# A change to a kernel

A Trainium2 kernel in raw Bass. Each change is traced through the code before it is run; then its result is given, and at the end why.

## The inputs

From the reference program:

~~~python
kernel_name = 'mk_xattn_ffn_d1_seqx_r8_f188b9'
~~~

The reference program's inputs, by name, type and shape:

~~~text
x: float32 [8, 128, 256]
ctx_2048: float32 [8, 128, 256]
L0_xattn_time_decay: float32 [256]
L0_xattn_time_first: float32 [256]
L0_ffn_norm_w: float32 [256]
L0_ffn_gate_w: float32 [32, 256]
L0_ffn_w13: float32 [32, 256, 256]
L0_ffn_w2: float32 [32, 128, 256]
L0_ffn_shared_gate_w: float32 [256, 128]
L0_ffn_shared_up_w: float32 [256, 128]
L0_ffn_shared_down_w: float32 [128, 256]
~~~

## The kernel

This version passes the check below. Parts that the changes do not touch are left out, as marked.

~~~python
import concourse.bass as bass
from concourse import mybir
from contextlib import ExitStack
F32 = mybir.dt.float32
BF16 = mybir.dt.bfloat16
I32 = mybir.dt.int32
U32 = mybir.dt.uint32
ALU = mybir.AluOpType
ACT = mybir.ActivationFunctionType
AX = mybir.AxisListType
P = 128
B, T, C = 8, 128, 256
E, K, F = 32, 4, 128
CAP = 2 * B * T * K // E
HC = C // P
MORE = 3 * P // 2
ROWS_E = B * T
LN_EPS, RMS_EPS = 1e-5, 1e-6
EXP_LN = 6
PICKS = B * T * K
RW = C + 2 * K
TAG, PICK = C, C + K
OUTSIDE = 16384
U_MAX = 60.0
SUMS_DVE = B // 2
DIAG_FROM = 6
FIRST = 2
W2L = 4
W13L = 8
EARLY = 7
REST_AT = (6, 10)
RMS_MEAN = (1.0 + RMS_EPS) ** -0.5
XB = 6
ZROWS = 4
ZEXP = 8
BITS = 16
PAIRS = E // 2 - 1
EARLY_OUT = 2 + 3 * (PAIRS - 1)
ALL_YO = 3 * PAIRS + 2
def xattn_moe(nc, x, ctx_in, time_decay, time_first, norm_w, gate_w, w13, w2, sh_gate, sh_up, sh_down, out):
    ctx = ExitStack()
    with ctx:
        def sb(name, shape, dt=F32):
            return ctx.enter_context(nc.sbuf_tensor(name, shape, dt))
        def sem(name):
            return ctx.enter_context(nc.semaphore(name))
        rows_in = nc.dram_tensor("rows_in", (E * ROWS_E, RW), F32, kind="Internal").ap()
        rows_out = nc.dram_tensor("rows_out", (PICKS, C), F32, kind="Internal").ap()
        last_rows = nc.dram_tensor("last_rows", (E, C), F32, kind="Internal").ap()
# ... lines 50 to 87 left out
        inv_top = sb("inv_top", [P, HC])
        top = sb("top", [P, HC])
        decay = sb("decay", [P, 2, HC, T])
        gw = sb("gw", [E, C])
# ... lines 92 to 96 left out
        ln_ve1 = sb("ln_ve1", [P, B])
        eps2 = sb("eps2", [P, 2])
        nws = sb("nws", [P, HC])
        rstd1 = sb("rstd1", [P, B])
        nb1 = sb("nb1", [P, B])
        ek = sb("ek", [P, 2, C])
        ekv = sb("ekv", [P, 2, C])
        S = sb("S", [P, 2, 2, HC, T])
        ND = sb("ND", [P, 2, 2, HC, T])
        ln_den = sb("ln_den", [P, 2, HC, T])
        R0 = sb("R0", [P, 2, HC, T])
        DR = sb("DR", [P, 2, HC, T])
        R = sb("R", [P, 2, HC, T])
        Y = sb("Y", [P, 2, HC, T])
        st2 = sb("st2", [P, 2, 6])
        mv2 = sb("mv2", [P, 2, 2])
        ve2 = sb("ve2", [P, 2, 2])
        ln_ve2 = sb("ln_ve2", [P, 2, 2])
        rs2 = sb("rs2", [P, 2, 2])
        one_rs2 = sb("one_rs2", [P, 2, 1])
        nm2 = sb("nm2", [P, 2, 1])
        nb2 = sb("nb2", [P, 2, 2])
        n_row = sb("n_row", [P, B, RW])
        hT = sb("hT", [P, B, HC, T])
        act_s = sb("act_s", [P, B // 4, 2 * T])
        top8 = sb("top8", [P, B, 8])
        picks = sb("picks", [P, B, 16], I32)
        ew = sb("ew", [P, B, K])
        esum = sb("esum", [P, B])
        rsum = sb("rsum", [P, B])
        onehot = sb("onehot", [P, 2, K, E], BF16)
        earlier = sb("earlier", [P, 2, K, E], BF16)
# ... lines 129 to 145 left out
        G = [w13_all[:, E - 4 * (k + 1):E - 4 * k].rearrange("p e h a f -> p (e h a f)").rearrange("p (b c) -> p b c", b=B)
# ... lines 147 to 149 left out
        bank = [ctx.enter_context(nc.psum_tensor(f"bank{i}", [P, 512], F32)) for i in range(8)]
        XT = [bank[j][:, :].rearrange("p (a h t) -> p a h t", a=2, h=HC) for j in range(2)]
        YT = [bank[2 + j][:, 0:C] for j in range(2)]
        NT = [bank[4 + j][:, 0:C].rearrange("p (h t) -> p h t", h=HC) for j in range(2)]
        LG = bank[6][:, 0:E]
        PO = bank[7][:, 0:E]
        TOT = bank[7][:, 128:128 + E]
        GWT = bank[7][:, 320:320 + HC * E].rearrange("p (h e) -> p h e", h=HC)
        TOPT = bank[7][0:1, 384:384 + P]
        COLT = bank[7][:, 256:256 + 3 * HC]
        FX = [bank[j][:, :].rearrange("p (h s) -> p h s", h=HC) for j in range(2)]
        FG = [bank[2 + j][:, :].rearrange("p (a s) -> p a s", a=2) for j in range(2)]
        SG = [bank[q][:, :].rearrange("p (a s) -> p a s", a=2) for q in (3, 2)]
        FT = [bank[q][:, 0:C] for q in (6, 7, 0, 1)]
        FY = [bank[4 + j][:, :].rearrange("p (a c) -> p a c", a=2) for j in range(2)]
        names = """colT_ready cols6_done x0_in x1_in v0_in v1_in col_in gw_in sh_in sdn_in zero_set consts ident_set tri_set
            st1_done mv1_done low_done ln_ve1_done rstd1_done nb1_done decay_e tf_clamped cols_done decay_done gwT_ready gwT_done
            ek_ready ekv_ready xt_ready col0_done scan_done nd_done ln_ready r0_ready dr_done recip_done y_ready x1_ready st2_done
            mv2_done ve2_done ln_ve2_done rs2_done nm2_done one_rs2_done nb2_done n_ready base_ready nt_ready hT_ready lg_ready
            top_ready idx_done expert_ready expo_done ew_ready esum_done rsum_done w_pick_done same_done same_w_done w_done diag_done onehot_done earlier_done
            pos_ready odd_done mirror_done mirrored_done extras_done pair_done crowd_done picked_done slot_v_done slot_ready own_done owned_done pick_ready fits_done last_all_done last_set slot_max_done topT_ready slot_top_done overflow_done fixed pickno_ready
            sh_g sh_s sh_a tot_ready big_done bit_set halves_done beyond_done sh_y sh_b f_xt f_x f_g f_s f_a f_y f_z f_yo filled_done tail_part res_ready tile_summed tile_ready""".split()
        s = {n: sem(n) for n in names}
        scattered = [sem(f"scattered{r}") for r in range(K)]
        w13_in = [sem(f"w13_in{g}") for g in range(W13L)]
        w2_in = [sem(f"w2_in{g}") for g in range(W2L)]
        xg_in = [sem(f"xg_in{q}") for q in range(XB)]
        row_out = [sem(f"row_out{r}") for r in range(3)]
        gathered = [sem(f"gathered{r}") for r in range(K - 2)]
        third_gathered = [sem(f"third_gathered{h}") for h in range(2)]
        last_gathered = [sem(f"last_gathered{c}") for c in range(B - SUMS_DVE)]
        last_stored = [sem(f"last_stored{m}") for m in range(2)]
        zeroed = [sem(f"zeroed{a}") for a in range(2)]
        last_in = sem("last_in")
# ... lines 184 to 186 left out
        def expert(i):
            return E - 1 - i
        def main(e):
            return e % 2
        def extra(e):
            return 1 - e % 2
        def run(stages):
            for n in range(min(lag for lag, _ in stages), B + max(lag for lag, _ in stages)):
                for lag, stage in stages:
                    if 0 <= n - lag < B:
                        stage(n - lag, (n - lag) % 2)
        def first_of(m):
            return 2 * m + 1
        def second_of(m):
            return 2 * m + 2
        def store_last(queue, m):
            lo, hi = (E // 2, E) if m == 0 else (0, E // 2)
            for o in range(2):
                p, a = (P - 1, 1) if o == 0 else (0, 0)
                queue.dma_start(last_rows[lo:hi].rearrange("(g m o) c -> g m o c", g=1, o=2)[:, :, o, :],
                                w13_all[p:p + 1, lo + o:hi:2, a].rearrange("p e a f -> p e (a f)")).then_inc(last_stored[m], 16)
        block = ctx.enter_context(nc.Block())
        @block.sync
        def _(sp):
# ... lines 211 to 219 left out
            def load_w13(g):
                sp.dma_start(w13_all[:, E - (g + 1) * n:E - g * n].rearrange("p e h a f -> p (e h) (a f)"),
                             w13[E - (g + 1) * n:E - g * n].rearrange("e (h p) f -> p (e h) f", p=P)).then_inc(w13_in[g], 16)
            def load_w2(g):
                sp.dma_start(w2_all[:, E - (g + 1) * m:E - g * m, :],
                             w2[E - (g + 1) * m:E - g * m].rearrange("e p c -> p e c"))\
                    .then_inc(w2_in[g], 16)
# ... lines 227 to 229 left out
            for a in range(2):
                for o, lo in ((0, a * zn), (1, (ROWS_E - (a + 1) * P) // ZROWS)):
                    for m in range(0, E // 2, ZEXP):
                        sp.dma_start(zv[lo:lo + zn, m:m + ZEXP, o, :],
                                     zeros[0:P:ZROWS, :].unsqueeze(1).to_broadcast([zn, ZEXP, ZROWS * RW]))\
                            .then_inc(zeroed[a], 16)
            sp.dma_start(sgu[:, :, 0, :], sh_gate.rearrange("(h p) f -> p h f", p=P)).then_inc(s["sh_in"], 16)
# ... lines 237 to 242 left out
            def load_rows(i):
                first = expert(i) * ROWS_E + expert(i) % 2 * (ROWS_E - CAP)
                sp.dma_start(xg[i % XB][:, :, :], rows_in[first:first + CAP, :].rearrange("(a p) c -> p a c", p=P))\
                    .then_inc(xg_in[i % XB], 16)
# ... lines 247 to 291 left out
        def _(pool):
            pool.memset(zeros, 0.0).then_inc(s["zero_set"], 1)
            pool.memset(ident[:, :], 0.0).then_inc(s["ident_set"], 1)
            pool.memset(tri[:, :], 1.0).then_inc(s["tri_set"], 1)
            pool.memset(eps2[:, 0:1], LN_EPS).then_inc(s["consts"], 1)
            pool.memset(eps2[:, 1:2], LN_EPS * RMS_EPS / (1.0 + RMS_EPS)).then_inc(s["consts"], 1)
            pool.memset(ones[:, :], 1.0).then_inc(s["consts"], 1)
            pool.memset(earlier[:, 0], 0.0).then_inc(s["consts"], 1)
# ... lines 300 to 317 left out
            for i in range(4):
                odd = bit[:, :].rearrange("p (g o n) -> p g o n", o=2, n=1 << i)[:, :, 1, :]
                pool.wait_ge(s["bit_set"], i + 1)
                pool.tensor_scalar(odd, odd, float(1 << (1 << i)), None, ALU.mult).then_inc(s["bit_set"], 1)
            def scatter(b, ranks):
                if b == 0:
                    pool.wait_ge(zeroed[0], 16 * E // ZEXP)
                if b == 1:
                    pool.wait_ge(zeroed[1], 16 * E // ZEXP)
                pool.wait_ge(s["n_ready"], b + 1)
                pool.wait_ge(s["slot_ready"], b + 1)
                for k in ranks:
                    pool.indirect_dma_start(rows_in, bass.IndirectOffsetOnAxis(ap=slot_all[:, b, k:k + 1], axis=0),
                                            n_row[:, b, :], None)\
                        .then_inc(scattered[k], 16)
# ... lines 333 to 339 left out
            def scatter_out(e, a, settled):
                pool.indirect_dma_start(rows_out, bass.IndirectOffsetOnAxis(ap=pick_idx[:, e, a:a + 1], axis=0),
                                        yo[e][:, a, :], None, bounds_check=PICKS - 1, oob_is_err=False)\
                    .then_inc(settled, 16)
            pool.sem_inc(s["fixed"], 1)
            def single_out(i, asked, yo_count, settled):
                pool.wait_ge(s["pick_ready"], asked)
                pool.wait_ge(s["f_yo"], yo_count)
                scatter_out(expert(i), main(expert(i)), settled)
                scatter_out(expert(i), extra(expert(i)), settled)
# ... lines 350 to 364 left out
            with pool.If(flag != 0):
# ... lines 366 to 373 left out
                for m in range(B * K):
                    pool.tensor_copy(last_idx[:, 0:1], last_all[:, m:m + 1]).then_inc(s["last_set"], 1)
                    pool.tensor_copy(last_idx[:, 1:2], late_all[:, m:m + 1]).then_inc(s["last_set"], 1)
                    pool.wait_ge(s["last_set"], 2 * m + 2)
                    pool.indirect_dma_start(late_row[:, :], None, last_rows,
                                            bass.IndirectOffsetOnAxis(ap=last_idx[:, 0:1], axis=0),
                                            bounds_check=E - 1, oob_is_err=False).then_inc(last_in, 16)
                    pool.wait_ge(last_in, 16 * (m + 1))
                    pool.indirect_dma_start(rows_out, bass.IndirectOffsetOnAxis(ap=last_idx[:, 1:2], axis=0),
                                            late_row[:, :], None, bounds_check=PICKS - 1, oob_is_err=False)\
                        .then_inc(late_out, 16)
                    pool.wait_ge(late_out, 16 * (PAIRS + m + 1))
                pool.sem_inc(s["fixed"], 1)
        @block.scalar
        def _(act):
# ... lines 389 to 391 left out
            act.wait_ge(s["colT_ready"], 1)
            act.activation(cols6[:, :], COLT, ACT.Copy).then_inc(s["cols6_done"], 1)
            act.wait_ge(s["cols6_done"], 1)
            act.activation(etd[:, :], td, ACT.Exp).then_inc(s["decay_e"], 1)
            act.wait_ge(s["decay_e"], 1)
            act.activation(dcol[:, :], etd[:, :], ACT.Exp, scale=-1.0).then_inc(s["cols_done"], 1)
            act.activation(nws[:, :], nw, ACT.Copy, scale=RMS_MEAN).then_inc(s["cols_done"], 1)
            act.wait_ge(s["consts"], 8)
            def first_scales(n, lo, hi):
                act.wait_ge(s["mv1_done"], hi)
                act.activation(ln_ve1[:, lo:hi], mv1[:, lo:hi, 1], ACT.Ln, bias=eps2[:, 0:1]).then_inc(s["ln_ve1_done"], 1)
                act.wait_ge(s["ln_ve1_done"], n + 1)
                act.activation(rstd1[:, lo:hi], ln_ve1[:, lo:hi], ACT.Exp, scale=-0.5).then_inc(s["rstd1_done"], 1)
            first_scales(0, 0, FIRST)
            act.wait_ge(s["tf_clamped"], 1)
            act.activation(ucol[:, :], tfc[:, :], ACT.Exp).then_inc(s["cols_done"], 1)
            act.wait_ge(s["low_done"], 1)
            act.activation(top[:, :], low[:, :], ACT.Exp, scale=-1.0).then_inc(s["cols_done"], 1)
            act.activation(inv_top[:, :], low[:, :], ACT.Exp).then_inc(s["cols_done"], 1)
            act.wait_ge(s["gwT_ready"], 1)
            act.activation(gwT[:, :, :], GWT, ACT.Copy).then_inc(s["gwT_done"], 1)
            act.wait_ge(s["cols_done"], 5)
            def exp_k(b, j):
                if b == FIRST:
                    first_scales(1, FIRST, B)
                act.wait_ge(s["nb1_done"], 1 if b < FIRST else 2)
                if b >= 2:
                    act.wait_ge(s["xt_ready"], b - 1)
                act.activation(ek[:, j, :], x_all[:, bass.ds(b, 1), :].rearrange("p o c -> p (o c)"), ACT.Exp,
                               bias=nb1[:, bass.ds(b, 1)], scale=rstd1[:, bass.ds(b, 1)]).then_inc(s["ek_ready"], 1)
            def first_reciprocal(b, j):
                act.wait_ge(s["nd_done"], HC * (b + 1))
                act.wait_ge(s["col0_done"], b + 1)
                if b >= 2:
                    act.wait_ge(s["y_ready"], b - 1)
                    act.wait_ge(s["r0_ready"], HC * (b - 1))
                for h in range(HC):
                    act.activation(ln_den[:, j, h, :], ND[:, j, 0, h, :], ACT.Ln, scale=inv_top[:, h:h + 1])\
                        .then_inc(s["ln_ready"], 1)
                for h in range(HC):
                    act.wait_ge(s["ln_ready"], HC * b + h + 1)
                    act.activation(R0[:, j, h, :], ln_den[:, j, h, :], ACT.Exp, bias=low[:, h:h + 1], scale=-1.0)\
                        .then_inc(s["r0_ready"], 1)
            def shifts(b, j):
                act.wait_ge(s["mv2_done"], b + 1)
                if b >= 2:
                    act.wait_ge(s["base_ready"], b - 1)
                act.activation(nm2[:, j, :], mv2[:, j, 0:1], ACT.Copy, scale=-1.0).then_inc(s["nm2_done"], 1)
                act.wait_ge(s["ve2_done"], b + 1)
                act.activation(ln_ve2[:, j, :], ve2[:, j, :], ACT.Ln).then_inc(s["ln_ve2_done"], 1)
                act.wait_ge(s["ln_ve2_done"], b + 1)
                act.activation(rs2[:, j, :], ln_ve2[:, j, :], ACT.Exp, scale=-0.5).then_inc(s["rs2_done"], 1)
                act.wait_ge(s["rs2_done"], b + 1)
                act.activation(one_rs2[:, j, :], rs2[:, j, 0:1], ACT.Copy, bias=1.0).then_inc(s["one_rs2_done"], 1)
                act.wait_ge(s["nm2_done"], b + 1)
                act.activation(nb2[:, j, :], rs2[:, j, :], ACT.Copy, scale=nm2[:, j, :]).then_inc(s["nb2_done"], 1)
            def normed(b, j):
                act.wait_ge(s["nb2_done"], b + 1)
                act.activation(n_row[:, b, 0:C], YT[j], ACT.Identity, bias=nb2[:, j, 1:2],
                               scale=rs2[:, j, 1:2]).then_inc(s["n_ready"], 1)
            def base(b, j):
                act.wait_ge(s["one_rs2_done"], b + 1)
                act.activation(base_all[:, bass.ds(b, 1), :].rearrange("p o c -> p (o c)"), YT[j], ACT.Identity,
                               bias=nb2[:, j, 0:1], scale=one_rs2[:, j, :]).then_inc(s["base_ready"], 1)
            def normed_T(b, j):
                act.wait_ge(s["nt_ready"], b + 1)
                for h in range(HC):
                    act.activation(hT[:, b, h, :], NT[j][:, h, :], ACT.Copy, scale=nws[:, h:h + 1]).then_inc(s["hT_ready"], 1)
            run([(0, first_reciprocal), (1, shifts), (1, normed), (1, base), (1, normed_T), (-2, exp_k)])
            act.wait_ge(s["expo_done"], 1)
            act.activation(ew[:, :, :], expo[:, :, :], ACT.Exp).then_inc(s["ew_ready"], 1)
            def shared_silu(c):
                act.wait_ge(s["sh_g"], c + 1)
                if c < 2:
                    act.activation(sg[:, c, :], FG[c][:, 0, :], ACT.Silu).then_inc(s["sh_s"], 1)
                else:
                    act.activation(act_s[:, c - 2, :], SG[c - 2][:, 0, :], ACT.Silu).then_inc(s["sh_s"], 1)
            for c in range(2):
                shared_silu(c)
            def rows_to_sbuf(e, j):
                act.wait_ge(s["f_xt"], e + 1)
                for h in range(HC):
                    last = act.activation(xT[:, j, h, :], FX[j][:, h, :], ACT.Copy, scale=nws[:, h:h + 1])
                last.then_inc(s["f_x"], 1)
            def silu(e, j):
                act.wait_ge(s["f_g"], e + 1)
                act.activation(sg[:, j, :], FG[j][:, 0, :], ACT.Silu).then_inc(s["f_s"], 1)
            def weight_diagonal(q):
                b, r = SUMS_DVE + q // K, q % K
                if q == 0:
                    act.wait_ge(s["w_done"], 1)
                act.activation(diag[:, q // K, r, :], ident[:, :], ACT.Copy, scale=w_all[:, b, r:r + 1])\
                    .then_inc(s["diag_done"], 1)
            def free_rows(m):
                one, two = expert(first_of(m)), expert(second_of(m))
                act.wait_ge(s["f_yo"], 3 * m + 2)
                act.wait_ge(s["pick_ready"], m + 2)
                act.activation(yo[two][:, extra(two), :], yo[one][:, extra(one), :], ACT.Copy, scale=free[:, m:m + 1])\
                    .then_inc(s["f_z"], 1)
            rows_to_sbuf(0, 0)
# ... lines 492 to 507 left out
            for q in range(B - SUMS_DVE):
                act.wait_ge(s["tile_summed"], q + 1)
                act.activation(total[:, q, :], FT[q], ACT.Copy).then_inc(s["tile_ready"], 1)
                if q % 2:
                    act.wait_ge(s["tile_ready"], q + 1)
# ... lines 513 to 516 left out
        def _(dve):
            def first_shift(n, lo, hi):
                dve.wait_ge(s["mv1_done"], hi)
                dve.wait_ge(s["rstd1_done"], n + 1)
                dve.scalar_tensor_tensor(out=nb1[:, lo:hi], in0=mv1[:, lo:hi, 0], scalar=-1.0, in1=rstd1[:, lo:hi],
                                         op0=ALU.mult, op1=ALU.mult).then_inc(s["nb1_done"], 1)
            def first_stats(lo, hi):
                for b in range(lo, hi):
                    dve.bn_stats(st1[:, b, :], x_all[:, b, :]).then_inc(s["st1_done"], 1)
                dve.wait_ge(s["st1_done"], hi)
                for b in range(lo, hi):
                    dve.bn_aggr(mv1[:, b, :], st1[:, b, :]).then_inc(s["mv1_done"], 1)
# ... lines 529 to 533 left out
            dve.wait_ge(s["tf_clamped"], 1)
            dve.tensor_scalar(low[:, :], tfc[:, :], 0.0, -1.0, ALU.max, ALU.mult).then_inc(s["low_done"], 1)
            dve.wait_ge(s["cols_done"], 1)
            for h in range(HC):
                dve.tensor_copy(decay[:, :, h, 1:T], dcol[:, h:h + 1].rearrange("p (a b) -> p a b", a=1)
                                .to_broadcast([P, 2, T - 1])).then_inc(s["decay_done"], 1)
            dve.memset(decay[:, :, :, 0:1], 0.0).then_inc(s["decay_done"], 1)
            dve.wait_ge(s["decay_done"], HC + 1)
            dve.wait_ge(s["cols_done"], 5)
            dve.wait_ge(s["consts"], 8)
            def others_stats(b, j):
                if b == 0:
                    dve.wait_ge(s["x1_in"], 16)
                    first_stats(FIRST, B)
            def others_shift(b, j):
                if b == 0:
                    first_shift(1, FIRST, B)
            def times_v(b, j):
                if b in (0, FIRST):
                    dve.wait_ge(s["v1_in" if b else "v0_in"], 16)
                dve.wait_ge(s["ek_ready"], b + 1)
                dve.tensor_tensor(ekv[:, j, :], ek[:, j, :], v_all[:, b, :], ALU.mult).then_inc(s["ekv_ready"], 1)
            def scan(b, j):
                dve.wait_ge(s["xt_ready"], b + 1)
                if b >= 2:
                    dve.wait_ge(s["nd_done"], HC * (b - 1))
                dve.tensor_tensor_scan(S[:, j].rearrange("p a h t -> p (a h t)"),
                                       decay[:, :, :, :].rearrange("p a h t -> p (a h t)"),
                                       XT[j].rearrange("p a h t -> p (a h t)"), 0.0, ALU.mult, ALU.add)\
                    .then_inc(s["scan_done"], 1)
            def num_den(b, j):
                if b >= 2:
                    dve.wait_ge(s["y_ready"], b - 1)
                dve.tensor_tensor(ND[:, j, :, :, 0], XT[j][:, :, :, 0], top[:, :].unsqueeze(1).to_broadcast([P, 2, HC]),
                                  ALU.mult).then_inc(s["col0_done"], 1)
                dve.wait_ge(s["scan_done"], b + 1)
                for h in range(HC):
                    dve.scalar_tensor_tensor(out=ND[:, j, :, h, 1:T], in0=XT[j][:, :, h, 1:T], scalar=ucol[:, h:h + 1],
                                             in1=S[:, j, :, h, 0:T - 1], op0=ALU.mult, op1=ALU.add)\
                        .then_inc(s["nd_done"], 1)
            def newton_product(b, j):
                dve.wait_ge(s["r0_ready"], HC * (b + 1))
                dve.wait_ge(s["nd_done"], HC * (b + 1))
                if b >= 2:
                    dve.wait_ge(s["recip_done"], b - 1)
                dve.scalar_tensor_tensor(out=DR[:, j], in0=ND[:, j, 0], scalar=-1.0, in1=R0[:, j],
                                         op0=ALU.mult, op1=ALU.mult).then_inc(s["dr_done"], 1)
            def newton_step(b, j):
                dve.wait_ge(s["dr_done"], b + 1)
                if b >= 2:
                    dve.wait_ge(s["y_ready"], b - 1)
                dve.scalar_tensor_tensor(out=R[:, j], in0=DR[:, j], scalar=2.0, in1=R0[:, j],
                                         op0=ALU.add, op1=ALU.mult).then_inc(s["recip_done"], 1)
            def quotient(b, j):
                dve.wait_ge(s["recip_done"], b + 1)
                if b >= 2:
                    dve.wait_ge(s["x1_ready"], b - 1)
                dve.tensor_tensor(Y[:, j], ND[:, j, 1], R[:, j], ALU.mult).then_inc(s["y_ready"], 1)
            def stats(b, j):
                dve.wait_ge(s["x1_ready"], b + 1)
                dve.bn_stats(st2[:, j, :], YT[j]).then_inc(s["st2_done"], 1)
            def mean_var(b, j):
                dve.wait_ge(s["st2_done"], b + 1)
                if b >= 2:
                    dve.wait_ge(s["nm2_done"], b - 1)
                dve.bn_aggr(mv2[:, j, :], st2[:, j, :]).then_inc(s["mv2_done"], 1)
            def variances(b, j):
                dve.wait_ge(s["mv2_done"], b + 1)
                if b >= 2:
                    dve.wait_ge(s["rs2_done"], b - 1)
                dve.tensor_scalar(ve2[:, j, :], eps2[:, :], mv2[:, j, 1:2], None, ALU.add).then_inc(s["ve2_done"], 1)
            def top_logits(b, j):
                dve.wait_ge(s["lg_ready"], b + 1)
                dve.max(top8[:, b, :], LG).then_inc(s["top_ready"], 1)
            def top_experts(b, j):
                dve.wait_ge(s["top_ready"], b + 1)
                dve.max_index(picks[:, b, 0:8].bitcast(U32), top8[:, b, :], LG).then_inc(s["idx_done"], 1)
            def picks_in_order(b, j):
                dve.wait_ge(s["idx_done"], b + 1)
                if b == 0:
                    dve.wait_ge(s["pickno_ready"], 1)
                dve.max(n_row[:, b, TAG:RW], picks[:, b, :].rearrange("p (g n) -> p g n", g=2)[:, :, 0:K])\
                    .then_inc(s["expert_ready"], 1)
            def one_hot(b, j):
                dve.wait_ge(s["expert_ready"], b + 1)
                with nc.allow_low_precision("zeros and ones"):
                    dve.tensor_tensor(onehot[:, j, :, :], iota_e[:, :].unsqueeze(1).to_broadcast([P, K, E]),
                                      n_row[:, b, TAG:TAG + K].unsqueeze(2).to_broadcast([P, K, E]), ALU.is_equal)\
                        .then_inc(s["onehot_done"], 1)
            def earlier_picks(b, j):
                dve.wait_ge(s["onehot_done"], b + 1)
                if b >= 1:
                    dve.wait_ge(s["pos_ready"], b)
                with nc.allow_low_precision("whole numbers up to 8"):
                    dve.tensor_tensor(earlier[:, 1 - j], earlier[:, j], onehot[:, j], ALU.add).then_inc(s["earlier_done"], 1)
                if b == B - 1:
                    dve.tensor_tensor(expo[:, :, :], top8[:, :, 0:K], top8[:, :, 0:1].to_broadcast([P, B, K]), ALU.subtract)\
                        .then_inc(s["expo_done"], 1)
            def picked_slots(b, j):
                dve.wait_ge(s["pos_ready"], b + 1)
                dve.tensor_tensor(picked[:, j], onehot[:, j, :, :], PO.unsqueeze(1).to_broadcast([P, K, E]),
                                  ALU.mult).then_inc(s["picked_done"], 1)
            def slot_numbers(b, j):
                dve.wait_ge(s["picked_done"], b + 1)
                with nc.allow_low_precision("row numbers are whole numbers below 2^15"):
                    dve.tensor_reduce(slot_v[:, j, :], picked[:, j], AX.X, ALU.add).then_inc(s["slot_v_done"], 1)
                    dve.wait_ge(s["slot_v_done"], b + 1)
                    dve.scalar_tensor_tensor(out=slot_all[:, b, :], in0=slot_v[:, j, :], scalar=-1.0, in1=slot_v[:, j, :],
                                             op0=ALU.mult, op1=ALU.max).then_inc(s["slot_ready"], 1)
            run([(0, scan), (0, num_den), (-1, times_v), (0, others_stats), (1, stats), (1, mean_var), (1, variances),
                 (2, top_logits), (2, top_experts), (2, picks_in_order), (2, one_hot), (2, earlier_picks),
                 (0, newton_product), (0, newton_step), (0, quotient), (0, others_shift), (2, picked_slots), (2, slot_numbers)])
            dve.wait_ge(s["tot_ready"], 1)
            dve.wait_ge(s["bit_set"], 5)
            for m, rows in enumerate((P, MORE)):
                dve.scalar_tensor_tensor(out=halves[:, m, :], in0=TOT, scalar=rows + 0.5, in1=bit[:, :], op0=ALU.is_gt,
                                         op1=ALU.mult).then_inc(s["halves_done"], 1)
            dve.wait_ge(s["halves_done"], 2)
            with nc.allow_low_precision("sums of different powers of two below 2^16"):
                dve.tensor_reduce(big[:, :, :], halves[:, :, :].rearrange("p m (g n) -> p m g n", n=BITS), AX.X, ALU.add)\
                    .then_inc(s["big_done"], 1)
            def shared_gated(c):
                dve.wait_ge(s["sh_s"], c + 1)
                if c < 2:
                    dve.tensor_tensor(act_t[:, c, :], sg[:, c, :], FG[c][:, 1, :], ALU.mult).then_inc(s["sh_a"], 1)
                else:
                    dve.tensor_tensor(act_s[:, c - 2, :], act_s[:, c - 2, :], SG[c - 2][:, 1, :], ALU.mult)\
                        .then_inc(s["sh_a"], 1)
            def shared_sum(c):
                dve.wait_ge(s["sh_y"], c + 1)
                dve.wait_ge(s["base_ready"], 2 * c + 2)
                dve.tensor_tensor(base_all[:, 2 * c:2 * c + 2, :], base_all[:, 2 * c:2 * c + 2, :], FY[c],
                                  ALU.add).then_inc(s["sh_b"], 1)
            def rows_beyond():
                dve.wait_ge(s["slot_ready"], B)
                dve.scalar_tensor_tensor(out=beyond[:, :, :], in0=n_row[:, :, TAG:TAG + K], scalar=float(-ROWS_E),
                                         in1=slot_all[:, :, :], op0=ALU.mult, op1=ALU.add).then_inc(s["beyond_done"], 1)
                dve.tensor_copy(odd_pick[:, :, :], n_row[:, :, TAG:TAG + K]).then_inc(s["odd_done"], 1)
                dve.wait_ge(s["odd_done"], 1)
                dve.tensor_scalar(odd_pick[:, :, :], odd_pick[:, :, :], 1, None, ALU.bitwise_and).then_inc(s["odd_done"], 1)
                dve.wait_ge(s["beyond_done"], 1)
                dve.tensor_scalar(mirror[:, :, :], beyond[:, :, :], -2.0, float(ROWS_E - 1), ALU.mult, ALU.add)\
                    .then_inc(s["mirror_done"], 1)
                dve.wait_ge(s["odd_done"], 2)
                dve.wait_ge(s["mirror_done"], 1)
                dve.tensor_tensor(mirror[:, :, :], mirror[:, :, :], odd_pick[:, :, :], ALU.mult).then_inc(s["mirrored_done"], 1)
                dve.wait_ge(s["mirrored_done"], 1)
                dve.tensor_tensor(beyond[:, :, :], beyond[:, :, :], mirror[:, :, :], ALU.add).then_inc(s["beyond_done"], 1)
                dve.tensor_scalar(extras[:, :], TOT[0:1, :], float(-P), 0.0, ALU.add, ALU.max).then_inc(s["extras_done"], 1)
                dve.wait_ge(s["extras_done"], 1)
                dve.tensor_reduce(pair_extras[:, :], extras[:, 1:E - 1].rearrange("p (m o) -> p m o", o=2), AX.X, ALU.add)\
                    .then_inc(s["pair_done"], 1)
                dve.wait_ge(s["pair_done"], 1)
# ... lines 687 to 690 left out
            def late_picks():
                dve.wait_ge(s["topT_ready"], 1)
                dve.tensor_reduce(slot_top[:, :], TOPT, AX.X, ALU.max).then_inc(s["slot_top_done"], 1)
                dve.tensor_scalar(fits[:, :, :], beyond[:, :, :], float(CAP), float(OUTSIDE), ALU.is_lt, ALU.mult)\
                    .then_inc(s["fits_done"], 1)
                dve.wait_ge(s["fits_done"], 1)
                dve.tensor_tensor(last_all[:, :].rearrange("p (b k) -> p b k", b=B), fits[:, :, :],
                                  n_row[:, :, TAG:TAG + K], ALU.add).then_inc(s["last_all_done"], 1)
                dve.scalar_tensor_tensor(out=late_all[:, :].rearrange("p (b k) -> p b k", b=B), in0=fits[:, :, :],
                                         scalar=float(OUTSIDE), in1=n_row[:, :, PICK:PICK + K], op0=ALU.add, op1=ALU.add)\
                    .then_inc(s["last_all_done"], 1)
                dve.wait_ge(s["slot_top_done"], 1)
                dve.wait_ge(s["crowd_done"], 1)
                dve.tensor_scalar(crowd[:, :], crowd[:, :], float(P), float(CAP), ALU.is_gt, ALU.mult).then_inc(s["crowd_done"], 1)
                dve.wait_ge(s["crowd_done"], 2)
                dve.tensor_tensor(slot_top[:, :], slot_top[:, :], crowd[:, :], ALU.max).then_inc(s["slot_top_done"], 1)
                dve.wait_ge(s["slot_top_done"], 2)
                dve.tensor_scalar(overflow[:, :], slot_top[:, :], float(CAP), None, ALU.is_ge)\
                    .then_inc(s["overflow_done"], 1)
                dve.tensor_scalar(fix_count[:, :], slot_top[:, :], float(CAP), 1.0, ALU.is_ge, ALU.add)\
                    .then_inc(s["overflow_done"], 1)
            def weights_in_order():
                dve.wait_ge(s["ew_ready"], 1)
                dve.tensor_reduce(esum[:, :], ew[:, :, :], AX.X, ALU.add).then_inc(s["esum_done"], 1)
                dve.tensor_tensor(same[:, :, :, :], n_row[:, :, TAG:TAG + K].unsqueeze(3).to_broadcast([P, B, K, K]),
                                  picks[:, :, 0:K].unsqueeze(2).to_broadcast([P, B, K, K]), ALU.is_equal)\
# ... lines 717 to 727 left out
                dve.wait_ge(s["same_w_done"], 1)
                dve.tensor_reduce(w_all[:, :, :], same_w[:, :, :, :], AX.X, ALU.add).then_inc(s["w_done"], 1)
            def own_picks(i):
                rows, e = xg[i % XB], expert(i)
                dve.wait_ge(xg_in[i % XB], 16 * (i // XB + 1))
                dve.scalar_tensor_tensor(out=own[:, e], in0=rows[:, :, TAG:TAG + K], scalar=iota_e[:, e:e + 1],
                                         in1=rows[:, :, PICK:PICK + K], op0=ALU.is_equal, op1=ALU.mult)\
                    .then_inc(s["own_done"], 1)
            def picks_of_single(i):
                e, n = expert(i), 1 if i == 0 else 2 * PAIRS + 2
                own_picks(i)
                dve.wait_ge(s["own_done"], i + 1)
                dve.tensor_reduce(owned[:, e], own[:, e], AX.X, ALU.add).then_inc(s["owned_done"], 1)
                dve.wait_ge(s["owned_done"], n)
                dve.tensor_scalar(pick_idx[:, e, :], owned[:, e], float(OUTSIDE), None, ALU.add).then_inc(s["pick_ready"], 1)
            def picks_of_pair(m):
                one, two = expert(first_of(m)), expert(second_of(m))
                own_picks(first_of(m))
                own_picks(second_of(m))
                dve.wait_ge(s["own_done"], second_of(m) + 1)
                dve.tensor_reduce(owned[:, two:two + 2], own[:, two:two + 2], AX.X, ALU.add).then_inc(s["owned_done"], 1)
                dve.wait_ge(s["owned_done"], 2 * m + 2)
                theirs = owned[:, two, extra(two):extra(two) + 1]
                dve.tensor_scalar(filled[:, m:m + 1], theirs, 0.0, None, ALU.not_equal).then_inc(s["filled_done"], 1)
                dve.tensor_scalar(free[:, m:m + 1], theirs, 0.0, None, ALU.is_equal).then_inc(s["filled_done"], 1)
                dve.wait_ge(s["filled_done"], 2 * m + 2)
                dve.scalar_tensor_tensor(out=theirs, in0=owned[:, one, extra(one):extra(one) + 1],
# ... lines 755 to 759 left out
            def gated(e, j):
                dve.wait_ge(s["f_s"], e + 1)
                dve.tensor_tensor(act_t[:, j, :], sg[:, j, :], FG[j][:, 1, :], ALU.mult).then_inc(s["f_a"], 1)
            def rows_out_to_sbuf(i):
                e, m = expert(i), i // 2 - 1
                dve.wait_ge(s["f_y"], i + 1)
                if i % 2 or i == 0:
                    dve.tensor_copy(yo[e], FY[i % 2]).then_inc(s["f_yo"], 1)
                else:
                    dve.tensor_copy(yo[e][:, main(e), :], FY[i % 2][:, main(e), :]).then_inc(s["f_yo"], 1)
                    dve.wait_ge(s["f_z"], m + 1)
                    dve.scalar_tensor_tensor(out=yo[e][:, extra(e), :], in0=FY[i % 2][:, extra(e), :],
                                             scalar=filled[:, m:m + 1], in1=yo[e][:, extra(e), :],
                                             op0=ALU.mult, op1=ALU.add).then_inc(s["f_yo"], 1)
            for c in range(2):
                shared_gated(c)
# ... lines 776 to 795 left out
            for r in range(K):
                if r < K - 2:
                    dve.wait_ge(gathered[r], 16)
                for b in range(SUMS_DVE):
# ... lines 800 to 805 left out
                    dve.scalar_tensor_tensor(out=base_all[:, b, :], in0=G[r][:, 2 * b, :], scalar=w_all[:, b, r:r + 1],
                                             in1=base_all[:, b, :], op0=ALU.mult, op1=ALU.add)\
                        .then_inc(s["res_ready" if r == K - 1 else "tail_part"], 1)
        @block.tensor
        def _(pe):
            pe.wait_ge(s["ident_set"], 2)
            pe.wait_ge(s["col_in"], 48)
            nc.tensor.transpose(COLT, rows6[:, :], ident[0:3 * HC, 0:3 * HC]).then_inc(s["colT_ready"], 1)
            pe.wait_ge(s["gw_in"], 16)
            pe.wait_ge(s["cols6_done"], 1)
            for h in range(HC):
                last = nc.tensor.transpose(GWT[:, h, :], gw[:, h * P:(h + 1) * P], ident[0:E, 0:E])
            last.then_inc(s["gwT_ready"], 1)
            pe.wait_ge(s["gwT_done"], 1)
            pe.wait_ge(s["tri_set"], 2)
            pe.wait_ge(s["consts"], 8)
            def to_channels(b, j):
                pe.wait_ge(s["ekv_ready"], b + 1)
                if b >= 2:
                    pe.wait_ge(s["nd_done"], 2 * b - 2)
                    pe.wait_ge(s["col0_done"], b - 1)
                for a, src in enumerate((ek, ekv)):
                    for h in range(HC):
                        last = nc.tensor.transpose(XT[j][:, a, h, :], src[:, j, h * P:(h + 1) * P], ident[:, :])
                last.then_inc(s["xt_ready"], 1)
            def residual_in(b, j):
                if b == 0:
                    pe.wait_ge(s["x0_in"], 16)
                if b == FIRST:
                    pe.wait_ge(s["x1_in"], 16)
                if b >= 2:
                    pe.wait_ge(s["base_ready"], b - 1)
                nc.tensor.matmul(YT[j], ident[:, :], x_all[:, b, :], start=True, stop=False)
            def to_tokens(b, j):
                pe.wait_ge(s["y_ready"], b + 1)
                for h in range(HC):
                    last = nc.tensor.matmul(YT[j][:, h * P:(h + 1) * P], Y[:, j, h, :], ident[:, :], start=False,
                                            stop=(h == HC - 1))
                last.then_inc(s["x1_ready"], 1)
            def normed_to_channels(b, j):
                pe.wait_ge(s["n_ready"], b + 1)
                if b >= 2:
                    pe.wait_ge(s["hT_ready"], HC * (b - 1))
                for h in range(HC):
                    last = nc.tensor.transpose(NT[j][:, h, :], n_row[:, b, h * P:(h + 1) * P], ident[:, :])
                last.then_inc(s["nt_ready"], 1)
            def logits(b, j):
                if b == B - 1:
                    pe.wait_ge(s["base_ready"], B - 1)
                    pe.wait_ge(s["sh_in"], 32)
                    for h in range(HC):
                        shared_part(0, 0, h)
                pe.wait_ge(s["hT_ready"], HC * (b + 1))
                if b >= 1:
                    pe.wait_ge(s["idx_done"], b)
                for h in range(HC):
                    last = nc.tensor.matmul(LG, hT[:, b, h, :], gwT[:, h, :], start=(h == 0), stop=(h == HC - 1))
                last.then_inc(s["lg_ready"], 1)
            def positions(b, j):
                if b >= 1:
# ... lines 866 to 876 left out
            def shared_part(c, a, h):
                GU = FG[c] if c < 2 else SG[c - 2]
                product = nc.tensor.matmul(GU[:, a, :].rearrange("p (b t) -> p b t", b=2), sgu[:, h, a, :],
                                           hT[:, 2 * c:2 * c + 2, h, :], start=(h == 0), stop=(h == HC - 1))
                if a == 1 and h == HC - 1:
                    product.then_inc(s["sh_g"], 1)
            run([(-1, to_channels), (0, residual_in), (2, positions), (1, normed_to_channels), (0, to_tokens), (1, logits)])
            shared_part(0, 1, 1)
            pe.wait_ge(s["base_ready"], B)
            shared_part(1, 0, 0)
            pe.wait_ge(s["picked_done"], B)
# ... lines 888 to 898 left out
            def second(e):
                return flags[0][expert(e) // BITS] & (1 << expert(e) % BITS)
            def third(e):
                return flags[1][expert(e) // BITS] & (1 << expert(e) % BITS)
            def shared_down(c):
                pe.wait_ge(s["sh_a"], c + 1)
                for a in range(2):
                    last = nc.tensor.matmul(FY[c][:, a, :], act_t[:, c, a * P:(a + 1) * P], sdn[:, :], start=True, stop=True)
                last.then_inc(s["sh_y"], 1)
# ... lines 908 to 911 left out
            def transpose_half(e, j, a):
                for h in range(HC):
                    last = nc.tensor.transpose(FX[j][:, h, a * P:(a + 1) * P], xg[e % XB][:, a, h * P:(h + 1) * P],
                                               ident[:, :])
                return last
            def rows_to_channels(e, j, second):
                pe.wait_ge(xg_in[e % XB], 16 * (e // XB + 1))
                with pe.If(second != 0):
                    transpose_half(e, j, extra(expert(e)))
                transpose_half(e, j, main(expert(e))).then_inc(s["f_xt"], 1)
            def gate_up_slots(e, j, slots):
                lo = expert(e) % 2 * (CAP - slots)
                for a in range(2):
                    for h in range(HC):
                        last = nc.tensor.matmul(FG[j][:, a, lo:lo + slots], w13_all[:, expert(e), h, a, :],
                                                xT[:, j, h, lo:lo + slots], start=(h == 0), stop=(h == HC - 1))
                last.then_inc(s["f_g"], 1)
            def gate_up(e, j, second, third):
                if e % (E // W13L) == 0:
                    pe.wait_ge(w13_in[e // (E // W13L)], 16)
                pe.wait_ge(s["f_x"], e + 1)
                with pe.If(third != 0):
                    gate_up_slots(e, j, CAP)
                with pe.Else():
                    with pe.If(second != 0):
                        gate_up_slots(e, j, MORE)
                    with pe.Else():
                        gate_up_slots(e, j, P)
            def down_half(e, j, a):
                return nc.tensor.matmul(FY[j][:, a, :], act_t[:, j, a * P:(a + 1) * P], w2_all[:, expert(e), :],
                                        start=True, stop=True)
            def down(e, j, second):
                if e % (E // W2L) == 0:
                    pe.wait_ge(w2_in[e // (E // W2L)], 16)
                pe.wait_ge(s["f_a"], e + 1)
                with pe.If(second != 0):
                    down_half(e, j, extra(expert(e)))
                down_half(e, j, main(expert(e))).then_inc(s["f_y"], 1)
# ... lines 950 to 988 left out
_INS = ['x', 'ctx_2048', 'L0_xattn_time_decay', 'L0_xattn_time_first', 'L0_ffn_norm_w', 'L0_ffn_gate_w',
        'L0_ffn_w13', 'L0_ffn_w2', 'L0_ffn_shared_gate_w', 'L0_ffn_shared_up_w', 'L0_ffn_shared_down_w']
def kernel(**inputs):
# ... lines 992 to 997 left out
    for name in _INS:
        a = _np.ascontiguousarray(inputs[name])
        arrays[f"in_{name}_dram"] = a
        args.append(nc.dram_tensor(f"in_{name}_dram", a.shape, _mybir.dt.from_np(a.dtype), kind="ExternalInput").ap())
    args.append(nc.dram_tensor("out_dram", (B, T, C), _mybir.dt.float32, kind="ExternalOutput").ap())
# ... lines 1003 to 1006 left out
~~~

## The check

Each version is built for the chip and then run in the instruction-level simulator with its race detector on. The run must end, and the outputs must be finite and agree with the reference within bounds. A version can fail by a data race, a semaphore race, a deadlock, NaN or inf, wrong values, a read of memory that it has not written, or a refusal by the build. The simulator fills memory that was never written with NaN and refuses most reads of bytes that still belong to an earlier tile.

## Change 1, to the kernel above

~~~diff
--- before.py
+++ after.py
@@ -110,7 +110,6 @@
         Y = sb("Y", [P, 2, HC, T])
         st2 = sb("st2", [P, 2, 6])
         mv2 = sb("mv2", [P, 2, 2])
-        ve2 = sb("ve2", [P, 2, 2])
         ln_ve2 = sb("ln_ve2", [P, 2, 2])
         rs2 = sb("rs2", [P, 2, 2])
         one_rs2 = sb("one_rs2", [P, 2, 1])
@@ -165,7 +164,7 @@
         names = """colT_ready cols6_done x0_in x1_in v0_in v1_in col_in gw_in sh_in sdn_in zero_set consts ident_set tri_set
             st1_done mv1_done low_done ln_ve1_done rstd1_done nb1_done decay_e tf_clamped cols_done decay_done gwT_ready gwT_done
             ek_ready ekv_ready xt_ready col0_done scan_done nd_done ln_ready r0_ready dr_done recip_done y_ready x1_ready st2_done
-            mv2_done ve2_done ln_ve2_done rs2_done nm2_done one_rs2_done nb2_done n_ready base_ready nt_ready hT_ready lg_ready
+            mv2_done ln_ve2_done rs2_done nm2_done one_rs2_done nb2_done n_ready base_ready nt_ready hT_ready lg_ready
             top_ready idx_done expert_ready expo_done ew_ready esum_done rsum_done w_pick_done same_done same_w_done w_done diag_done onehot_done earlier_done
             pos_ready odd_done mirror_done mirrored_done extras_done pair_done crowd_done picked_done slot_v_done slot_ready own_done owned_done pick_ready fits_done last_all_done last_set slot_max_done topT_ready slot_top_done overflow_done fixed pickno_ready
             sh_g sh_s sh_a tot_ready big_done bit_set halves_done beyond_done sh_y sh_b f_xt f_x f_g f_s f_a f_y f_z f_yo filled_done tail_part res_ready tile_summed tile_ready""".split()
@@ -419,9 +418,16 @@
                     act.wait_ge(s["xt_ready"], b - 1)
                 act.activation(ek[:, j, :], x_all[:, bass.ds(b, 1), :].rearrange("p o c -> p (o c)"), ACT.Exp,
                                bias=nb1[:, bass.ds(b, 1)], scale=rstd1[:, bass.ds(b, 1)]).then_inc(s["ek_ready"], 1)
+            def first_column(b, j):
+                act.wait_ge(s["xt_ready"], b + 1)
+                if b >= 2:
+                    act.wait_ge(s["y_ready"], b - 1)
+                for h in range(HC):
+                    act.activation(ND[:, j, :, h, 0], XT[j][:, :, h, 0], ACT.Copy, scale=top[:, h:h + 1])\
+                        .then_inc(s["col0_done"], 1)
             def first_reciprocal(b, j):
                 act.wait_ge(s["nd_done"], HC * (b + 1))
-                act.wait_ge(s["col0_done"], b + 1)
+                act.wait_ge(s["col0_done"], HC * (b + 1))
                 if b >= 2:
                     act.wait_ge(s["y_ready"], b - 1)
                     act.wait_ge(s["r0_ready"], HC * (b - 1))
@@ -437,9 +443,9 @@
                 if b >= 2:
                     act.wait_ge(s["base_ready"], b - 1)
                 act.activation(nm2[:, j, :], mv2[:, j, 0:1], ACT.Copy, scale=-1.0).then_inc(s["nm2_done"], 1)
-                act.wait_ge(s["ve2_done"], b + 1)
-                act.activation(ln_ve2[:, j, :], ve2[:, j, :], ACT.Ln).then_inc(s["ln_ve2_done"], 1)
-                act.wait_ge(s["ln_ve2_done"], b + 1)
+                for c in range(2):
+                    act.activation(ln_ve2[:, j, c:c + 1], mv2[:, j, 1:2], ACT.Ln, bias=eps2[:, c:c + 1]).then_inc(s["ln_ve2_done"], 1)
+                act.wait_ge(s["ln_ve2_done"], 2 * (b + 1))
                 act.activation(rs2[:, j, :], ln_ve2[:, j, :], ACT.Exp, scale=-0.5).then_inc(s["rs2_done"], 1)
                 act.wait_ge(s["rs2_done"], b + 1)
                 act.activation(one_rs2[:, j, :], rs2[:, j, 0:1], ACT.Copy, bias=1.0).then_inc(s["one_rs2_done"], 1)
@@ -457,7 +463,7 @@
                 act.wait_ge(s["nt_ready"], b + 1)
                 for h in range(HC):
                     act.activation(hT[:, b, h, :], NT[j][:, h, :], ACT.Copy, scale=nws[:, h:h + 1]).then_inc(s["hT_ready"], 1)
-            run([(0, first_reciprocal), (1, shifts), (1, normed), (1, base), (1, normed_T), (-2, exp_k)])
+            run([(0, first_column), (0, first_reciprocal), (1, shifts), (1, normed), (1, base), (1, normed_T), (-2, exp_k)])
             act.wait_ge(s["expo_done"], 1)
             act.activation(ew[:, :, :], expo[:, :, :], ACT.Exp).then_inc(s["ew_ready"], 1)
             def shared_silu(c):
@@ -564,8 +570,6 @@
             def num_den(b, j):
                 if b >= 2:
                     dve.wait_ge(s["y_ready"], b - 1)
-                dve.tensor_tensor(ND[:, j, :, :, 0], XT[j][:, :, :, 0], top[:, :].unsqueeze(1).to_broadcast([P, 2, HC]),
-                                  ALU.mult).then_inc(s["col0_done"], 1)
                 dve.wait_ge(s["scan_done"], b + 1)
                 for h in range(HC):
                     dve.scalar_tensor_tensor(out=ND[:, j, :, h, 1:T], in0=XT[j][:, :, h, 1:T], scalar=ucol[:, h:h + 1],
@@ -574,6 +578,7 @@
             def newton_product(b, j):
                 dve.wait_ge(s["r0_ready"], HC * (b + 1))
                 dve.wait_ge(s["nd_done"], HC * (b + 1))
+                dve.wait_ge(s["col0_done"], HC * (b + 1))
                 if b >= 2:
                     dve.wait_ge(s["recip_done"], b - 1)
                 dve.scalar_tensor_tensor(out=DR[:, j], in0=ND[:, j, 0], scalar=-1.0, in1=R0[:, j],
@@ -596,12 +601,8 @@
                 dve.wait_ge(s["st2_done"], b + 1)
                 if b >= 2:
                     dve.wait_ge(s["nm2_done"], b - 1)
+                    dve.wait_ge(s["ln_ve2_done"], 2 * (b - 1))
                 dve.bn_aggr(mv2[:, j, :], st2[:, j, :]).then_inc(s["mv2_done"], 1)
-            def variances(b, j):
-                dve.wait_ge(s["mv2_done"], b + 1)
-                if b >= 2:
-                    dve.wait_ge(s["rs2_done"], b - 1)
-                dve.tensor_scalar(ve2[:, j, :], eps2[:, :], mv2[:, j, 1:2], None, ALU.add).then_inc(s["ve2_done"], 1)
             def top_logits(b, j):
                 dve.wait_ge(s["lg_ready"], b + 1)
                 dve.max(top8[:, b, :], LG).then_inc(s["top_ready"], 1)
@@ -640,7 +641,7 @@
                     dve.wait_ge(s["slot_v_done"], b + 1)
                     dve.scalar_tensor_tensor(out=slot_all[:, b, :], in0=slot_v[:, j, :], scalar=-1.0, in1=slot_v[:, j, :],
                                              op0=ALU.mult, op1=ALU.max).then_inc(s["slot_ready"], 1)
-            run([(0, scan), (0, num_den), (-1, times_v), (0, others_stats), (1, stats), (1, mean_var), (1, variances),
+            run([(0, scan), (0, num_den), (-1, times_v), (0, others_stats), (1, stats), (1, mean_var),
                  (2, top_logits), (2, top_experts), (2, picks_in_order), (2, one_hot), (2, earlier_picks),
                  (0, newton_product), (0, newton_step), (0, quotient), (0, others_shift), (2, picked_slots), (2, slot_numbers)])
             dve.wait_ge(s["tot_ready"], 1)
@@ -823,7 +824,7 @@
                 pe.wait_ge(s["ekv_ready"], b + 1)
                 if b >= 2:
                     pe.wait_ge(s["nd_done"], 2 * b - 2)
-                    pe.wait_ge(s["col0_done"], b - 1)
+                    pe.wait_ge(s["col0_done"], HC * (b - 1))
                 for a, src in enumerate((ek, ekv)):
                     for h in range(HC):
                         last = nc.tensor.transpose(XT[j][:, a, h, :], src[:, j, h * P:(h + 1) * P], ident[:, :])
~~~

### Trace

1. The diff, hunk by hunk.
 - The SBUF buffer `ve2` is removed.
 - The semaphore `ve2_done` leaves `names`.
 - Scalar engine: new stage `first_column`, which reads `XT[j]` (PSUM banks 0 and 1) and `top`, writes column 0 of `ND`, and increments `col0_done` twice per batch. `first_reciprocal` now waits for `HC * (b + 1)`.
 - Scalar engine, `shifts`: two `Ln` activations from `mv2` with bias `eps2[:, c:c + 1]`. `ln_ve2_done` counts 2 per batch.
 - Scalar `run` list: `(0, first_column)` is placed first.
 - Vector engine, `num_den`: the column 0 product is removed.
 - `newton_product`: gains a wait on `col0_done`.
 - `mean_var`: gains a wait on `ln_ve2_done`. `variances` is removed, and its entry leaves `run`.
 - Tensor engine, `to_channels`: the wait becomes `HC * (b - 1)`.

2. Removed names. No printed line of the new version reads `ve2` or waits on `ve2_done`. Lines 50 to 87 and others are left out, but of the users printed before, `variances` was removed and `shifts` was rewritten. This closes as far as the printed lines show.

3. `col0_done` counts, HC = 2. `first_column` increments once per h, so batches 0..b give 2(b+1).
 - b=0: `first_reciprocal` and `newton_product` wait for 2.
 - b=4: they wait for 10.
 - b=7: they wait for 16, the final total.
 - `to_channels(b)` for b=2 waits for 2 (batch 0 read), for b=5 waits for 8, and for b=7 waits for 12 (batches 0..5).
 The transposes into `XT[j]` for b therefore follow the Scalar read of b-2. Only the Scalar engine increments this semaphore, and its queue is strict FIFO, so no other increment can meet a wait.

4. Does `top` hold data before `first_column`? It is written by `act.activation(top[:, :], low[:, :], ACT.Exp, scale=-1.0)`, the fourth `cols_done`, and `act.wait_ge(s["cols_done"], 5)` precedes `run`. The operand form `ACT.Copy, scale=` with a `[P, 1]` column is that of `hT` with `nws[:, h:h + 1]`. The input `XT[j][:, :, h, 0]` is [128, 2] fp32 in PSUM, which the Scalar engine may read. The output `ND[:, j, :, h, 0]` is [128, 2] in SBUF. The product per (a, h) is XT times top[h], as the broadcast gave. Legal and equal in value.

5. `ND` reuse. Does `first_column(b)` overwrite column 0 while batch b-2 is still read? The readers are `Ln` on the Scalar engine, `newton_product` and `quotient`. The line `act.wait_ge(s["y_ready"], b - 1)` follows `quotient(b-2)`, which follows `recip_done`, `dr_done` and `r0_ready`, hence the `Ln` as well. For b=2 it waits for 1, for b=7 for 6. `quotient(b)` reads `ND[:, j, 1]` after the Vector engine has already passed the `col0_done` wait in `newton_product(b)`. Vector writes columns 1:T and Scalar writes column 0 at the same time. Elements 1..127 and element 0 of each row are disjoint bytes in SBUF, so no byte is shared.

6. `shifts`. `ln_ve2[:, j, 0]` = ln(var + LN_EPS), and column 1 uses the second eps, the same sums `variances` made. `eps2` is ready by `act.wait_ge(s["consts"], 8)`. The wait `2 * (b + 1)` is 2 at b=0, 8 at b=3, 16 at b=7; the totals match. Could the second use of `ln_ve2[:, j]` overwrite it before the `Exp` of b-2 read it? `shifts(b-1)` waited for `rs2_done` of b, so `Exp` of b-2 is complete. `rs2` itself is guarded by `base_ready` at b-1, and `normed` precedes `base` on the same queue. Ordered.

7. `mv2`. `bn_aggr(b)` overwrites the slot read by `nm2` and both `Ln` of b-2. It waits for `nm2_done` b-1 and `ln_ve2_done` 2(b-1): at b=2, 1 and 2; at b=7, 6 and 12. Both are exact.

8. Waits that left with `variances`: `mv2_done` b+1 and `rs2_done` b-1 on the Vector queue. Did `mv2_done` protect `st2`? `bn_stats(b)` overwrites the `st2[:, j]` read by `bn_aggr(b-2)`. The remaining chain is: `bn_aggr(b-2)` increments `mv2_done`, `shifts(b-2)` waits for it, `base(b-2)` increments `base_ready`, `residual_in(b)` waits for `base_ready` b-1, `to_tokens(b)` increments `x1_ready`, and `stats(b)` waits for `x1_ready` b+1. For b=2 every link holds. `rs2_done` protected only `ve2`, which is gone.

9. Deadlock. At trip n the Scalar queue runs `first_column(n)`, `first_reciprocal(n)`, `shifts(n-1)`, ..., `exp_k(n+2)`. `first_column(n)` needs `xt_ready` n+1, hence `to_channels(n)` at Tensor trip n-1, which needs `exp_k(n)` at Scalar trip n-2 and `col0_done` 2(n-1) from Scalar trip n-2. Start: n=-2 runs `exp_k(0)`, n=-1 runs `exp_k(1)`, n=0 finds `xt_ready` 1. `first_reciprocal(n)` needed `nd_done`, hence `xt_ready`, already. There is no cycle, and n=7 closes alike.

10. PSUM banks. `XT[j]` is all of bank j over 128 partitions. Accesses for batch 0, bank 0:
 - Vector: `scan(0)` waits for `xt_ready` 1 and reads all 512 columns; then `num_den(0)` waits for `scan_done` 1 and reads `XT[j][:, :, h, 1:T]`.
 - Scalar: `first_column(0)` waits for `xt_ready` 1 and reads `XT[j][:, :, h, 0]`.
 Does anything order the Scalar reads with the Vector reads? The Scalar stage waits for neither `scan_done` nor `nd_done`; its other wait, `y_ready`, concerns b-2. The Vector stages wait for `col0_done` only in `newton_product`, after both bank reads. So nothing orders them: both start on the same `xt_ready` increment. Before the change only the Vector queue read this bank between the transposes of `to_channels`.

11. Is a read against a read harmless? The Trainium skill's PSUM page says no: any two different engines among Tensor, Scalar and Vector on one bank and 32-partition quadrant at once raise `PSUM_COLLISION`, Scalar read with Vector read included and disjoint columns included, and colliding reads return wrong data. Here all four quadrants are shared, for b = 0..7. Other printed pairs on a shared bank are ordered: the Vector `gated` read of `FG[j][:, 1]` waits for `f_s`, after the Scalar `Silu` read of `FG[j][:, 0]`; the `normed` read of `YT[j]` follows `stats` through `mv2_done`. This new pair is the one without such an edge. A checker that looks only for overlapping bytes with a write would let it pass, and that is the remaining doubt.

12. Weighing. Counts, buffer reuse, values and progress all close. The one fault found is the unordered Scalar and Vector access to banks 0 and 1, present from batch 0 on, before any output is formed. The forecast is a PSUM bank conflict between `first_column` and `scan` or `num_den`, reported as a data race, with a real chance of passing if read pairs are not counted.

Verdict before the run: it fails with a data race (chance of passing: 36 in 100).

### Result

The version failed with a data race.

~~~text
PsumBankConflict: PSUM bank conflict (core 0): Activation READ(bank0) and the earlier DVE READ(bank0) both use PSUM bank 0, partitions 0-31, and nothing orders them: the earlier instruction is DVE instruction #12 and engine Activation is only synchronized with DVE instructions through #11.
Prior Instruction I-1558 : DVE TensorScalarPtr wait:S[xt_ready]>=1 out=[dt.float32@S_set:[[1024, 128], [1, 512]]] in=[dt.float32@decay_set:[[512, 128], [1, 512]], 0, dt.float32@bank0_set:[[512, 128], [1, 512]]] op0=AluOpType.mult reverse0=False op1=AluOpType.add reverse1=False apply_transpose=False is_tensor_scalar_addr=False is_scalar_tensor_tensor=True is_tensor_tensor_scan=True negate_second_output=False  update:S[scan_done]++1
Current Instruction I-1014 : ACT Activation wait:S[xt_ready]>=1 out=[dt.float32@ND_set:[[1024, 128], [256, 2]]] in=[dt.float32@bank0_set:[[512, 128], [256, 2]], 0, dt.float32@top_set:[[2, 128], [1, 1]], 0] func=ActivationFunctionType.Copy  update:S[col0_done]++1
~~~

## Trying a fix

Step 10 found this: I-1558 is `scan(0)`, DVE instruction #12; I-1014 is the first `first_column(0)` read. Both wait only for `xt_ready` 1; Activation's order stops at #11. `nd_done` at `HC * (b + 1)` orders it behind both Vector readers, `scan` and `num_den`.

~~~diff
--- before.py
+++ after.py
@@ -421,4 +421,5 @@
             def first_column(b, j):
                 act.wait_ge(s["xt_ready"], b + 1)
+                act.wait_ge(s["nd_done"], HC * (b + 1))
                 if b >= 2:
                     act.wait_ge(s["y_ready"], b - 1)
~~~

For batch b the count 2(b+1) includes both `num_den` products, which follow `scan_done`, so the Scalar reads come last; `to_channels(b + 2)` already waits for their `col0_done`. No cycle arises, because `num_den` does not wait for `col0_done` and `first_reciprocal` already waited for the same `nd_done` count. A hidden fault in the new `mv2` or `st2` reuse is the remaining risk, and a small one, since those chains close. Chance of passing: 92 in 100.

The patched version passed the check.

The run confirms that the added wait suffices and that the check finds no second fault behind the first; the patched version was not run on a chip. The patch cures the fault: both `num_den` products read the bank, so the full `nd_done` count is needed. It gives up the overlap of `first_column` with the Vector reads and leaves the `xt_ready` wait redundant. Every part of the change remains.

## Why change 1 failed

The deciding rule is on the PSUM page of the Trainium skill: two engines may not use one bank and 32-partition quadrant at once, two reads at disjoint columns included. Before the change the Vector queue alone read these banks between the transposes of `to_channels`, with the column 0 product in `num_den`. A run on a chip would go wrong where the reads overlap: the page measured `PSUM_COLLISION`, status 1004 and wrong data for colliding Scalar and Vector reads. This kernel on a chip: not run.

The trace in hindsight. Step 10 decided it, and step 11 supplied the read-against-read rule. The run settles the doubt in step 11 about a checker that lets read pairs pass: this one counts them.

The recounts of steps 3, 6 and 7 hold: 16 `col0_done`, 16 `ln_ve2_done`, and 12 at b=7 for the waits of `to_channels` on `col0_done` and of `mean_var` on `ln_ve2_done`. The patched version keeps `first_column` and the rewritten `shifts` and `mean_var`, so steps 3, 4 and 6 to 8 describe code that passed; of step 5, only the write of column 0 at the same time as columns 1:T is gone, since it now follows them. Step 2 rested partly on left-out lines.

To carry over. When a PSUM read or write moves from one engine to another, check that it is ordered with every access of other engines to that bank and quadrant, reads at other columns included; a shared wait on the producer does not order two readers.
